# A change to a kernel

A Trainium2 kernel in raw Bass. Each change is traced through the code before it is run; then its result is given, and at the end why.

## The inputs

From the reference program:

~~~python
kernel_name = 'mk_lm_tower_d2_tok_ids1024_r4_830126'
~~~

The reference program's inputs, by name, type and shape:

~~~text
x: int32 [16, 128]
L0_tok_domain_map: int32 [50257]
L0_tok_emb_table: float32 [50257, 256]
L0_tok_W_exp: float32 [8, 32, 256]
L0_tok_W_proj: float32 [8, 256, 32]
L0_attn_in_proj_weight: float32 [3072, 256]
L0_attn_in_proj_bias: float32 [3072]
L0_attn_out_proj_weight: float32 [256, 1024]
L0_attn_out_proj_bias: float32 [256]
L0_ffn_gate_w: float32 [256, 8]
L0_ffn_gate_b: float32 [8]
L0_ffn_sw1: float32 [256, 256]
L0_ffn_sb1: float32 [256]
L0_ffn_sw2: float32 [256, 256]
L0_ffn_sb2: float32 [256]
L0_ffn_w1: float32 [8, 256, 256]
L0_ffn_b1: float32 [8, 256]
L0_ffn_w2: float32 [8, 256, 256]
L0_ffn_b2: float32 [8, 256]
L1_attn_pos: float32 [511, 1, 256]
L1_attn_in_proj_weight: float32 [768, 256]
L1_attn_in_proj_bias: float32 [768]
L1_attn_pos_proj_weight: float32 [256, 256]
L1_attn_pos_proj_bias: float32 [256]
L1_attn_out_proj_weight: float32 [256, 256]
L1_attn_out_proj_bias: float32 [256]
L1_attn_r_w_bias: float32 [16, 16]
L1_attn_r_r_bias: float32 [16, 16]
L1_ffn_router_w1: float32 [256, 128]
L1_ffn_router_w2: float32 [128, 16]
L1_ffn_w1: float32 [16, 256, 512]
L1_ffn_w2: float32 [16, 256, 512]
L1_ffn_w3: float32 [16, 512, 256]
~~~

## The kernel

This version passes the check below. Parts that the changes do not touch are left out, as marked.

~~~python
from contextlib import ExitStack
import concourse.bass as bass
import numpy as np
from concourse import mybir
F32 = mybir.dt.float32
F32R = mybir.dt.float32r
BF16 = mybir.dt.bfloat16
I32 = mybir.dt.int32
U32 = mybir.dt.uint32
ALU = mybir.AluOpType
ACT = mybir.ActivationFunctionType
X = mybir.AxisListType.X
P = 128
S = 16
F = 256
K = F // P
T = S * P
GB = P // S
NG = P // GB
BANK = 512
CH = T // BANK
EPS = 1e-5
NDOM, DEXP = 8, 32
H0, D0 = 16, 64
# ... lines 25 to 27 left out
H1, D1 = 16, 16
HG = 4
VW1 = D1 + 1
NPOS = 2 * S - 1
E1, FF1, CAP = 16, 512, 64
RH = 128
M1 = FF1 // P
def wait(engine, sem, value):
    if isinstance(value, int) and value <= 0:
        return
    engine.wait_ge(sem, value)
def three(hi_l, lo_l, hi_r, lo_r):
    return [(hi_l, hi_r), (hi_l, lo_r), (lo_l, hi_r)]
def accumulate(pe, out, pairs, first=True, last=True):
    for n, (lhs, rhs) in enumerate(pairs):
        mm = pe.matmul(out, lhs, rhs, start=first and n == 0, stop=last and n == len(pairs) - 1)
    return mm
class Chain:
    def __init__(self, engine, sem):
        self.engine, self.sem, self.n = engine, sem, 0
# ... lines 48 to 53 left out
class Space:
    def __init__(self, nc, ctx, stage):
        self.nc, self.ctx, self.stage, self.sems = nc, ctx, stage, []
    def sb(self, name, shape, dt=F32):
        return self.ctx.enter_context(self.nc.sbuf_tensor(f"{self.stage}_{name}", shape, dt))
    def ps(self, name, shape, dt=F32):
        return self.ctx.enter_context(self.nc.psum_tensor(f"{self.stage}_{name}", shape, dt))
    def sem(self, name):
        self.sems.append(self.nc.alloc_semaphore(f"{self.stage}_{name}"))
        return self.sems[-1]
# ... lines 64 to 68 left out
        sp = Space(nc, ctx, "const")
# ... lines 70 to 95 left out
def build_tokens(nc, c, h, ids_d, dmap_d, emb_d, wexp_d, wproj_d):
    with ExitStack() as ctx:
        sp = Space(nc, ctx, "tok")
# ... lines 99 to 101 left out
        keep = sp.sb("keep", [P, S, NDOM])
# ... lines 103 to 105 left out
        kept = [sp.sb(f"kept{i}", [P, F]) for i in range(2)]
# ... lines 107 to 202 left out
class Norm:
    def __init__(self, sp, c, h, x_hi, x_lo, grouped, bank, keep=None):
        self.c, self.h, self.x_hi, self.x_lo, self.grouped, self.keep = c, h, x_hi, x_lo, grouped, keep
# ... lines 206 to 210 left out
        self.xn = sp.sb("ln_xn", [P, 4, F])
        self.bank = bank
        self.stats_ok, self.mv_ok, self.var_ok = sp.sem("ln_stats_ok"), sp.sem("ln_mv_ok"), sp.sem("ln_var_ok")
# ... lines 214 to 220 stand in the diff
        return x[:, :, s * P:(s + 1) * P].rearrange("p k (g c) -> p k g c", c=GB)
    def turned_bank(self, s):
        return self.bank[s % 2][:, 0:F].rearrange("p (k g c) -> p k g c", k=K, c=GB)
    def vector(self, dve):
# ... lines 225 to 234 left out
        for s in range(S + 1):
# ... lines 236 to 243 stand in the diff
                z = s - 1
                dve.wait_ge(self.hi_ok, z + 1)
# ... lines 246 to 256 stand in the diff
        for s in range(S):
# ... lines 258 to 264 stand in the diff
            wait(pe, self.lo_ok, s - 1)
            for k in range(K):
                mm = pe.transpose(self.bank[s % 2][:, k * P:(k + 1) * P],
                                  self.xn[:, s % 4, k * P:(k + 1) * P], self.c["ident"][:])
            mm.then_inc(self.turned, 1)
def build_attention0(nc, c, h, w_d, bqk_d, bv_d, wo_d, bo_d):
    with ExitStack() as ctx:
        sp = Space(nc, ctx, "a0")
        x_hi, x_lo = sp.sb("x_hi", [P, K, T], F32R), sp.sb("x_lo", [P, K, T], F32R)
# ... lines 274 to 277 left out
        bv = sp.sb("bv", [P, H0 * D0])
        bo = sp.sb("bo", [P, F])
        wo = sp.sb("wo", [P, PAIRS, F])
# ... lines 281 to 287 stand in the diff
        o = [sp.sb(f"o{i}", [P, NG, P]) for i in range(2)]
        ot_hi, ot_lo = sp.sb("ot_hi", [P, T], F32R), sp.sb("ot_lo", [P, T], F32R)
        p_s = [sp.ps(f"p_s{i}", [P, BANK]) for i in range(2)]
        p_t, p_o = sp.ps("p_t", [P, BANK]), sp.ps("p_o", [P, BANK])
        p_qk, p_v = sp.ps("p_qk", [P, BANK]), sp.ps("p_v", [P, BANK])
        p_out = [sp.ps(f"p_out{i}", [P, BANK]) for i in range(2)]
        norm = Norm(sp, c, h, x_hi, x_lo, True, p_out)
# ... lines 295 to 300 left out
        v_made, v_copied = sp.sem("v_made"), sp.sem("v_copied")
        scored, top_ok, shifted, exped = sp.sem("scored"), sp.sem("top_ok"), sp.sem("shifted"), sp.sem("exped")
        turned, t_copied = sp.sem("turned"), sp.sem("t_copied")
        valued, inv_ok, o_ok = sp.sem("valued"), sp.sem("inv_ok"), sp.sem("o_ok")
# ... lines 305 to 307 left out
        def run(engine, unit):
            unit(-1, 1, project=True, attend=False, finish=False)
            unit(0, 0, project=True, attend=True, finish=False)
            unit(1, 1, project=True, attend=True, finish=True)
            with engine.Fori(1, PAIRS // 2 - 1) as i:
                unit(2 * i, 0, project=True, attend=True, finish=True)
                unit(2 * i + 1, 1, project=True, attend=True, finish=True)
            unit(PAIRS - 2, 0, project=True, attend=True, finish=True)
# ... lines 316 to 324 stand in the diff
            return bank[:].rearrange("p (g t c) -> p g t c", t=S, c=GB)
        @block.sync
        def _(sync):
            for p in range(2):
                sync.dma_start(w_raw[p][:], w_d[p]).then_inc(w_in[p], 16)
            for dst, src in ((bqk[:], bqk_d), (bv[:], bv_d[0:1].partition_broadcast(P)),
                             (bo[:], bo_d[0:1].partition_broadcast(P)), (wo[:], wo_d)):
                sync.dma_start(dst, src).then_inc(small_in, 16)
# ... lines 333 to 336 left out
        def _(pool):
            for i in range(2):
                pool.memset(v[i][:, :, :, D0:VW0], 1.0).then_inc(ones_ok, 1)
            pool.wait_ge(norm.xn_ok, S)
# ... lines 341 to 344 left out
        def _(pe):
# ... lines 346 to 348 left out
            def project_qk(p, j):
# ... lines 350 to 353 left out
                accumulate(pe, p_qk[:], [t for k in range(K) for t in three(
                    w_hi[:, k, cols], w_lo[:, k, cols], x_hi[:, k, toks], x_lo[:, k, toks])]).then_inc(qk_made, 1)
            def project_v(p, j):
                wait(pe, v_copied, 8 * p + j)
# ... lines 358 to 362 left out
            def project_out(p, q):
# ... lines 364 to 367 left out
                for t in range(2):
                    toks = slice((2 * q + t) * P, (2 * q + t + 1) * P)
                    mm = accumulate(pe, p_out[q % 2][:, t * F:(t + 1) * F],
                                    three(ot_hi[:, toks], ot_lo[:, toks], wo_hi[:], wo_lo[:]))
                mm.then_inc(out_made, 1)
            def unit(p, par, project, attend, finish):
# ... lines 374 to 389 stand in the diff
                        mm.then_inc(valued, 1)
                    if finish and j < 4:
                        pe.wait_ge(o_ok, 8 * p - 3 + j)
# ... lines 393 to 422 left out
        def _(act):
            norm.scalar(act)
            act.wait_ge(small_in, 64)
            def unit(p, par, project, attend, finish):
                if project:
# ... lines 428 to 430 left out
                    act.copy(w_hi[:], w_raw[1 - par][:]).then_inc(w_hi_ok, 1)
                    act.copy(bias[:], bqk[:, p + 1, :] if isinstance(p, int) else
                             bqk[:, bass.ds(p + 1, 1), :].squeeze(1)).then_inc(bias_ok, 1)
# ... lines 434 to 442 stand in the diff
                        wait(act, out_made, 8 * p - 8)
                        act.copy(ungrouped(ot_hi, j), out_view(p_out[j % 2])).then_inc(ot_hi_ok, 1)
                    if finish and j == 2:
                        act.copy(wo_hi[:], wo[:, p - 1, :] if isinstance(p, int) else
# ... lines 447 to 453 stand in the diff
                        wait(act, scored, 8 * p)
# ... lines 455 to 460 left out
        def _(dve):
            norm.vector(dve)
# ... lines 463 to 469 stand in the diff
                                  b.rearrange("p (e d) -> p e d", e=2).unsqueeze(1).to_broadcast([P, 2, 2, D0]),
                                  ALU.add).then_inc(v_copied, 1)
            def unit(p, par, project, attend, finish):
                if project:
                    dve.wait_ge(w_hi_ok, p + 2)
                    dve.tensor_tensor(w_lo[:], w_raw[1 - par][:], w_hi[:].bitcast(F32), ALU.subtract)\
                        .then_inc(w_lo_ok, 1)
# ... lines 477 to 489 stand in the diff
                    if attend:
                        ps = p_s[j % 2][:].rearrange("p (n c) -> p n c", n=4)
# ... lines 492 to 499 stand in the diff
                        dve.tensor_tensor(ungrouped(ot_lo, j), out_view(p_out[j % 2]),
                                          ungrouped(ot_hi, j).bitcast(F32), ALU.subtract)\
                            .then_inc(ot_lo_ok, 1)
                    if finish and j == 2:
# ... lines 504 to 512 stand in the diff
                            dve.wait_ge(out_made, 8 * p - 8 + q + 1)
# ... lines 514 to 519 left out
def build_ffn0(nc, c, h, gate_d, gate_b_d, w_d, b1_d, b2_d):
    NE = E0 + 1
    with ExitStack() as ctx:
        sp = Space(nc, ctx, "f0")
        x_hi, x_lo = sp.sb("x_hi", [P, K, T], F32R), sp.sb("x_lo", [P, K, T], F32R)
# ... lines 525 to 530 left out
        logit, prob = sp.sb("logit", [P, S, E0]), sp.sb("prob", [P, S, E0])
# ... lines 532 to 543 left out
        p_y = [sp.ps(f"p_y{i}", [P, BANK]) for i in range(2)]
        p_misc = [sp.ps(f"p_misc{i}", [P, BANK]) for i in range(2)]
        norm = Norm(sp, c, h, x_hi, x_lo, False, p_misc)
# ... lines 547 to 744 left out
def build_attention1(nc, c, h, wqk_d, bqk_d, wv_d, bv_d, pos_d, wp_d, bp_d, rw_d, rr_d, wo_d, bo_d):
    STEPS = 4 * HG
    JOBS = 12
    with ExitStack() as ctx:
        sp = Space(nc, ctx, "a1")
        x_hi, x_lo = sp.sb("x_hi", [P, K, T], F32R), sp.sb("x_lo", [P, K, T], F32R)
# ... lines 751 to 759 left out
        bq_rr, rw_rr = sp.sb("bq_rr", [P, HG]), sp.sb("rw_rr", [P, HG])
        p_t = sp.sb("p_t", [P, HG, NPOS + 1])
        shift = [sp.sb(f"shift{i}", [P, S, P]) for i in range(2)]
        hot = sp.sb("hot", [P, P])
        q0 = sp.sb("q_rr", [P, T])
# ... lines 765 to 771 stand in the diff
        o = sp.sb("o", [P, NG, F])
        p_s = [sp.ps(f"p_s{i}", [P, BANK]) for i in range(2)]
        p_turn, p_o = sp.ps("p_turn", [P, BANK]), sp.ps("p_o", [P, BANK])
        p_work = [sp.ps(f"p_work{i}", [P, BANK]) for i in range(2)]
        p_out = [sp.ps(f"p_out{i}", [P, BANK]) for i in range(2)]
        norm = Norm(sp, c, h, x_hi, x_lo, True, p_out)
# ... lines 778 to 783 left out
        scored, top_ok, shifted, exped = sp.sem("scored"), sp.sem("top_ok"), sp.sem("shifted"), sp.sem("exped")
        turned, t_copied = sp.sem("turned"), sp.sem("t_copied")
        valued, inv_ok, o_ok = sp.sem("valued"), sp.sem("inv_ok"), sp.sem("o_ok")
# ... lines 787 to 840 left out
        def _(pe):
# ... lines 842 to 858 left out
            def project(u, i):
# ... lines 860 to 867 left out
                else:
# ... lines 869 to 871 left out
                    for t in range(4):
                        time = 4 * (i - 4) + t
                        mm = pe.matmul(bank[:, t * P:(t + 1) * P], shift[u % 2][:, time, :],
                                       at_time(q0, time),
# ... lines 876 to 893 stand in the diff
                if r is not None:
                    pe.wait_ge(o_ok, min(STEPS * HG, 32 * (r // 4 + 1)) if r // 4 == 0 else 60 + r % 4 + 1)
# ... lines 896 to 925 left out
        def _(act):
            act.wait_ge(small_in, N_SMALL)
            act.copy(wv_hi[:], wv[:]).then_inc(const_hi, 1)
            act.copy(wo_hi[:], wo[:]).then_inc(const_hi, 1)
            norm.scalar(act)
            act.wait_ge(bias_ok, 2)
            def cut(u):
                act.wait_ge(w_in[u % 2], 16 * (u // 2 + 1))
                wait(act, work_made, job(u - 1, 0) if u >= 2 else 0)
                act.copy(wqk_hi[u % 2][:], wqk[u % 2][:]).then_inc(w_hi_ok, 1)
# ... lines 936 to 945 stand in the diff
                    act.wait_ge(o_turned, r + 1)
# ... lines 947 to 953 stand in the diff
# ... lines 954 to 961 left out
        def _(dve):
            dve.wait_ge(small_in, N_SMALL)
            dve.tensor_tensor(bq_rr[:], bqk[:, :, 0], rr[:], ALU.add).then_inc(bias_ok, 1)
            dve.tensor_tensor(rw_rr[:], rw[:], rr[:], ALU.subtract).then_inc(bias_ok, 1)
            dve.wait_ge(pos_made, 1)
            dve.tensor_tensor(p_t[:], p_work[0][:, 0:HG * (NPOS + 1)].rearrange("p (u r) -> p u r", u=HG),
                              bp[:].unsqueeze(2).to_broadcast([P, HG, NPOS + 1]), ALU.add).then_inc(pos_ok, 1)
            dve.wait_ge(const_hi, 2)
            dve.tensor_tensor(wv_lo[:], wv[:], wv_hi[:].bitcast(F32), ALU.subtract).then_inc(const_lo, 1)
            dve.tensor_tensor(wo_lo[:], wo[:], wo_hi[:].bitcast(F32), ALU.subtract).then_inc(const_lo, 1)
# ... lines 972 to 975 left out
            for i in range(NV):
                dve.wait_ge(work_made, i + 1)
                dve.tensor_tensor(v[:, 2 * i:2 * i + 2, :, 0:D1],
                                  p_work[i % 2][:].rearrange("p (g e d) -> p g e d", g=2, e=H1),
                                  bv[:].rearrange("p (e d) -> p e d", e=H1).unsqueeze(1)
                                  .to_broadcast([P, 2, H1, D1]), ALU.add).then_inc(work_free[i % 2], 1)
            def fill_shift(u):
                if u >= 2:
                    dve.wait_ge(work_made, job(u - 2, 8))
                for n in range(4):
                    rows = slice(32 * n, 32 * n + 32)
                    src = p_t[rows, u, :]
                    part = list(src.ap[0])
                    window = bass.AP(src.tensor, src.offset + S - 1, [part, [-1, S], [1, S]])
                    dve.tensor_copy(shift[u % 2][rows, :, 32 * n + D1:32 * n + 2 * D1], window).then_inc(shift_ok, 1)
            def step(u, j, g):
                if u < HG - 1 and j == 0:
                    dve.wait_ge(w_hi_ok, u + 2)
# ... lines 994 to 1005 stand in the diff
                    ps = p_s[g % 2][:].rearrange("p (n c) -> p n c", n=4)
# ... lines 1007 to 1014 stand in the diff
                    dve.wait_ge(ot_hi_ok, r + 1)
                    dve.tensor_tensor(ungrouped(x_lo, r), out_view(p_out[r % 2]), ungrouped(x_hi, r).bitcast(F32),
                                      ALU.subtract).then_inc(ot_lo_ok, 1)
                if u < HG - 1 and 4 <= j < 8:
                    n = job(u + 1, j)
                    dve.wait_ge(work_made, n + 1)
                    if u >= 1:
                        dve.wait_ge(scored, STEPS * u)
# ... lines 1023 to 1028 left out
                if u < HG - 1 and 8 <= j < 12:
                    n = job(u + 1, j)
                    dve.wait_ge(work_made, n + 1)
                    if u >= 1:
                        dve.wait_ge(scored, STEPS * u)
# ... lines 1034 to 1040 left out
            for i in range(S // 2):
                dve.wait_ge(out_made, i + 1)
# ... lines 1043 to 1049 stand in the diff
        x_hi, x_lo = sp.sb("x_hi", [P, K, T], F32R), sp.sb("x_lo", [P, K, T], F32R)
# ... lines 1051 to 1054 left out
        prob, best = sp.sb("prob", [P, HALVES, P]), sp.sb("best", [P, HALVES, CAP])
        best_i = sp.sb("best_i", [P, HALVES, CAP], U32)
        row = sp.sb("row", [P, HALVES])
        twice = sp.sb("twice", [P, 2, HALVES, 2, CAP])
# ... lines 1059 to 1065 stand in the diff
        shifted, exped, steps = sp.sem("shifted"), sp.sem("exped"), sp.sem("steps")
        none_ok = sp.sem("none_ok")
        twice_ok, slots_made, slots_ok = sp.sem("twice_ok"), sp.sem("slots_made"), sp.sem("slots_ok")
        block = ctx.enter_context(nc.Block())
# ... lines 1070 to 1075 stand in the diff
            sync.dma_start(r2[:], r2_d).then_inc(small_in, 16)
        @block.tensor
        def _(pe):
            norm.tensor(pe)
            pe.wait_ge(r1_lo_ok, 1)
            pe.wait_ge(norm.lo_ok, S)
            for i in range(CH):
                toks = slice(i * BANK, (i + 1) * BANK)
                wait(pe, act1_ok, i - 1)
                accumulate(pe, p_r1[i % 2][:], [t for k in range(K) for t in three(
                    r1_hi[:, k, :], r1_lo[:, k, :], x_hi[:, k, toks], x_lo[:, k, toks])]).then_inc(r1_made, 1)
# ... lines 1087 to 1113 left out
        def _(dve):
# ... lines 1115 to 1142 left out
            dve.tensor_copy(twice[:, 0], best[:].unsqueeze(2).to_broadcast(both)).then_inc(twice_ok, 1)
            dve.tensor_copy(twice[:, 1], best_i[:].unsqueeze(2).to_broadcast(both)).then_inc(twice_ok, 1)
            dve.wait_ge(slots_made, 1)
            dve.wait_ge(none_ok, 1)
            for odd in range(2):
                rows = slice(CAP * odd, CAP * odd + CAP)
                src = p_slot[rows, :].rearrange("p (a b odd e) -> p a b odd e", a=2, odd=2, e=E1)
                dve.tensor_copy(slot_w[rows, :, :], src[:, 0, :, odd, :]).then_inc(slots_ok, 1)
                dve.tensor_copy(slot_i[rows, :, :].rearrange("p (b odd) e -> p b odd e", odd=2)[:, :, odd, :],
                                src[:, 1, :, odd, :]).then_inc(slots_ok, 1)
    sp.close()
def build_ffn1(nc, c, h, r1_d, r2_d, w12_d, w3_d):
# ... lines 1155 to 1163 stand in the diff
        w12_hi = [sp.sb(f"w12_hi{i}", [P, 2, K, FF1], F32R) for i in range(2)]
        w12_lo = [sp.sb(f"w12_lo{i}", [P, 2, K, FF1], F32R) for i in range(2)]
        w3_hi = [sp.sb(f"w3_hi{i}", [P, M1, F], F32R) for i in range(2)]
        w3_lo = [sp.sb(f"w3_lo{i}", [P, M1, F], F32R) for i in range(2)]
# ... lines 1168 to 1174 stand in the diff
        hid = [sp.sb(f"hid{i}", [P, BANK]) for i in range(2)]
        hid_hi, hid_lo = sp.sb("hid_hi", [P, M1, BANK], F32R), sp.sb("hid_lo", [P, M1, BANK], F32R)
        y_hi, y_lo = sp.sb("y_hi", [P, 4, F], F32R), sp.sb("y_lo", [P, 4, F], F32R)
        p_gate = [sp.ps(f"p_gate{i}", [P, BANK]) for i in range(2)]
        p_value = [sp.ps(f"p_value{i}", [P, BANK]) for i in range(2)]
        p_y = [sp.ps(f"p_y{i}", [P, BANK]) for i in range(2)]
        p_take, p_put = sp.ps("p_take", [P, BANK]), sp.ps("p_put", [P, BANK])
        w12_in, w3_in = sp.sem("w12_in"), sp.sem("w3_in")
        w_hi_ok, w_lo_ok = sp.sem("w_hi_ok"), sp.sem("w_lo_ok")
# ... lines 1184 to 1190 stand in the diff
        put_made, added = sp.sem("put_made"), sp.sem("added")
        block = ctx.enter_context(nc.Block())
        def run(engine, expert):
            expert(0, 0, False, True)
            with engine.Fori(0, (E1 - 2) // 2) as i:
# ... lines 1196 to 1201 stand in the diff
        def _(sync):
# ... lines 1203 to 1209 left out
        def _(pool):
            def build_put(e, par):
# ... lines 1212 to 1214 left out
                for s in range(S):
                    if s >= NB and s % 2 == 0 and not (isinstance(e, int) and e < 2):
                        pool.wait_ge(put_made, 8 * e - 12 + (s - NB) // 2 + 1)
                        pool.sem_inc(put_begun, 1)
                    pool.tensor_scalar(put[par][:, s, :], c["iota_p"][:], place[par][:, s:s + 1], None,
                                       ALU.is_equal).then_inc(put_ok, 1)
# ... lines 1221 to 1225 left out
        @block.tensor
        def _(pe):
# ... lines 1228 to 1247 stand in the diff
                pe.wait_ge(y_lo_ok, 4 * m + q + 1)
                wait(pe, added, 4 * m + q)
                for odd in range(2):
                    mm = accumulate(pe, p_put[:, odd * F:(odd + 1) * F],
                                    [(put[par][:, 2 * (4 * cc + q) + odd, :], y[:, q, :]) for y in (y_hi, y_lo)])
                mm.then_inc(put_made, 1)
            def expand(par, cc, n, f, a, bank, free, made):
                wait(pe, free, 4 * n + f - 1)
                cols = slice(f * P, (f + 1) * P)
                accumulate(pe, bank[f % 2][:], [t for k in range(K) for t in three(
                    w12_hi[par][:, a, k, cols], w12_lo[par][:, a, k, cols],
                    xe[cc][0][:, k, :], xe[cc][1][:, k, :])]).then_inc(made, 1)
            def reduce(par, q, fs, last):
# ... lines 1261 to 1271 stand in the diff
                        if cc == 1:
                            put_back(e, par, 0, f)
# ... lines 1274 to 1300 stand in the diff
        @block.scalar
        def _(act):
            def cut(e, par, i):
                act.wait_ge(w3_in if i == 2 else w12_in, 16 * e + 16)
                wait(act, y_made, 8 * (e - 1))
                if i < 2:
                    act.copy(w12_hi[par][:, i], w12[:, i]).then_inc(w_hi_ok, 1)
                else:
# ... lines 1309 to 1322 stand in the diff
                    for f in range(M1):
                        act.wait_ge(gate_made, 4 * n + f + 1)
                        wait(act, hid_ok, 4 * n + f - 1)
# ... lines 1326 to 1335 stand in the diff
                    for q in range(4):
# ... lines 1337 to 1343 stand in the diff
            for i in range(3):
# ... lines 1345 to 1352 stand in the diff
            def cut(e, par, i):
# ... lines 1354 to 1356 left out
                dve.tensor_tensor(lo, raw, hi.bitcast(F32), ALU.subtract).then_inc(w_lo_ok, 1)
            def take_slots(e, par):
                wait(dve, y_hi_ok, 8 * (e - 1))
                wait(dve, y_lo_ok, 8 * (e - 1))
# ... lines 1361 to 1366 stand in the diff
                wait(dve, added, 4 * m + q)
                dve.tensor_tensor(h[:, s:s + 2, :], h[:, s:s + 2, :], p_put[:].rearrange("p (b f) -> p b f", b=2),
                                  ALU.add).then_inc(added, 1)
            def expert(e, par, before, more):
                for cc in range(2):
# ... lines 1372 to 1374 left out
                    for f in range(M1):
# ... lines 1376 to 1382 left out
                        dve.tensor_tensor(hid[f % 2][:], p_value[f % 2][:], silu[f % 2][:], ALU.mult)\
# ... lines 1384 to 1395 stand in the diff
            dve.tensor_copy(ident_r[:], c["ident"][:]).then_inc(ident_ok, 1)
# ... lines 1397 to 1402 stand in the diff
def build(nc, a, out):
    with ExitStack() as ctx:
        sp = Space(nc, ctx, "all")
        h = sp.sb("h", [P, S, F])
        c = {
            "ident": sp.sb("ident", [P, P]),
# ... lines 1409 to 1492 left out
~~~

## The check

Each version is built for the chip and then run in the instruction-level simulator with its race detector on. The run must end, and the outputs must be finite and agree with the reference within bounds. A version can fail by a data race, a semaphore race, a deadlock, NaN or inf, wrong values, a read of memory that it has not written, or a refusal by the build. The simulator fills memory that was never written with NaN and refuses most reads of bytes that still belong to an earlier tile.

## Change 1, to the kernel above

~~~diff
--- before.py
+++ after.py
@@ -214,7 +214,9 @@
         self.std_ok, self.rstd_ok = sp.sem("ln_std_ok"), sp.sem("ln_rstd_ok")
         self.xn_ok, self.turned = sp.sem("ln_xn_ok"), sp.sem("ln_turned")
         self.hi_ok, self.lo_ok = sp.sem("ln_hi_ok"), sp.sem("ln_lo_ok")
-        self.kept_hi, self.kept_lo = sp.sem("ln_kept_hi"), sp.sem("ln_kept_lo")
+        if keep:
+            self.rest = sp.sb("ln_rest", [P, 4, F])
+            self.kept, self.rest_ok, self.kept3 = sp.sem("ln_kept"), sp.sem("ln_rest_ok"), sp.sem("ln_kept3")
     def columns(self, x, s):
         if self.grouped:
             return group_view(x)[:, :, :, s, :]
@@ -236,8 +238,7 @@
             if s < S:
                 wait(dve, self.turned, s - 3)
                 if self.keep:
-                    wait(dve, self.kept_hi, s - 3)
-                    wait(dve, self.kept_lo, s - 3)
+                    wait(dve, self.rest_ok, s - 3)
                 dve.tensor_scalar(self.xn[:, s % 4, :], self.h[:, s, :], self.mv[:, s, 0:1],
                                   self.rstd[:, s:s + 1], ALU.subtract, ALU.mult).then_inc(self.xn_ok, 1)
             if s >= 1:
@@ -246,11 +247,24 @@
                 dve.tensor_tensor(self.columns(self.x_lo, z), self.turned_bank(z),
                                   self.columns(self.x_hi, z).bitcast(F32), ALU.subtract)\
                     .then_inc(self.lo_ok, 1)
-                if self.keep:
-                    dve.wait_ge(self.kept_hi, z + 1)
-                    dve.tensor_tensor(self.keep[1][:, z, :], self.xn[:, z % 4, :],
-                                      self.keep[0][:, z, :].bitcast(F32), ALU.subtract)\
-                        .then_inc(self.kept_lo, 1)
+                if self.keep and z >= 2:
+                    self.third(dve, z - 2)
+        if self.keep:
+            for z in (S - 2, S - 1):
+                self.third(dve, z)
+    def third(self, dve, s):
+        dve.wait_ge(self.kept, min(2 * s + 3, 2 * S))
+        dve.tensor_tensor(self.keep[2][:, s, :], self.rest[:, s % 4, :], self.keep[1][:, s, :], ALU.subtract)\
+            .then_inc(self.kept3, 1)
+    def second(self, act, s):
+        act.wait_ge(self.rest_ok, s + 1)
+        act.copy(self.keep[1][:, s, :], self.rest[:, s % 4, :]).then_inc(self.kept, 1)
+    def gpsimd(self, pool):
+        for s in range(S):
+            pool.wait_ge(self.kept, 2 * s + 1 if s == 0 else 2 * s)
+            wait(pool, self.kept3, s - 3)
+            pool.tensor_tensor(self.rest[:, s % 4, :], self.xn[:, s % 4, :], self.keep[0][:, s, :], ALU.subtract)\
+                .then_inc(self.rest_ok, 1)
     def scalar(self, act):
         act.wait_ge(self.var_ok, 1)
         act.activation(self.std[:], self.var[:], ACT.Sqrt).then_inc(self.std_ok, 1)
@@ -258,7 +272,11 @@
             act.wait_ge(self.turned, s + 1)
             act.copy(self.columns(self.x_hi, s), self.turned_bank(s)).then_inc(self.hi_ok, 1)
             if self.keep:
-                act.copy(self.keep[0][:, s, :], self.xn[:, s % 4, :]).then_inc(self.kept_hi, 1)
+                act.copy(self.keep[0][:, s, :], self.xn[:, s % 4, :]).then_inc(self.kept, 1)
+                if s >= 1:
+                    self.second(act, s - 1)
+        if self.keep:
+            self.second(act, S - 1)
     def tensor(self, pe):
         for s in range(S):
             pe.wait_ge(self.xn_ok, s + 1)
@@ -281,7 +299,7 @@
         wo_hi, wo_lo = sp.sb("wo_hi", [P, F], F32R), sp.sb("wo_lo", [P, F], F32R)
         q_k = [sp.sb(f"q_k{i}", [P, 2, T]) for i in range(2)]
         v = [sp.sb(f"v{i}", [P, NG, 2, VW0]) for i in range(2)]
-        prob = [sp.sb(f"prob{i}", [P, 4, P]) for i in range(2)]
+        prob = [sp.sb(f"prob{i}", [P, 4, P]) for i in range(4)]
         prob_t = [sp.sb(f"prob_t{i}", [P, 4, P]) for i in range(2)]
         top = [sp.sb(f"top{i}", [P, 4]) for i in range(2)]
         inv = [sp.sb(f"inv{i}", [P, 4]) for i in range(2)]
@@ -316,9 +334,9 @@
             unit(PAIRS - 1, 1, project=False, attend=True, finish=True)
             unit(PAIRS, 0, project=False, attend=False, finish=True)
         def turns(j, attend, finish):
-            return (attend and j >= 1) or (finish and j == 0)
+            return (attend and j >= 2) or (finish and j < 2)
         def values(j, attend, finish):
-            return (attend and j >= 2) or (finish and j < 2)
+            return (attend and j >= 3) or (finish and j < 3)
         def ungrouped(x, j):
             return x[:].rearrange("p (t g c) -> p g t c", t=S, g=NG)[:, 4 * j:4 * j + 4, :, :]
         def out_view(bank):
@@ -374,16 +392,16 @@
                 for j in range(8):
                     g = 8 * p + j
                     if turns(j, attend, finish):
-                        pe.wait_ge(exped, g)
-                        wait(pe, t_copied, g - 1)
+                        pe.wait_ge(exped, g - 1)
+                        wait(pe, t_copied, g - 2)
                         for n in range(4):
-                            mm = pe.transpose(p_t[:, n * P:(n + 1) * P], prob[(j - 1) % 2][:, n, :], c["ident"][:])
+                            mm = pe.transpose(p_t[:, n * P:(n + 1) * P], prob[(j - 2) % 4][:, n, :], c["ident"][:])
                         mm.then_inc(turned, 1)
                     if values(j, attend, finish):
-                        jj, vp = (j - 2) % 8, par if j >= 2 else 1 - par
-                        pe.wait_ge(t_copied, g - 1)
-                        pe.wait_ge(v_copied, 8 * p + (8 if j >= 2 else 0))
-                        wait(pe, o_ok, g - 2)
+                        jj, vp = (j - 3) % 8, par if j >= 3 else 1 - par
+                        pe.wait_ge(t_copied, g - 2)
+                        pe.wait_ge(v_copied, 8 * p + (8 if j >= 3 else 0))
+                        wait(pe, o_ok, g - 3)
                         for n in range(4):
                             mm = pe.matmul(p_o[:, n * VW0:(n + 1) * VW0], prob_t[jj % 2][:, n, :],
                                            v[vp][:, 4 * (jj % 4) + n, jj // 4, :], start=True, stop=True)
@@ -434,9 +452,9 @@
                 for j in range(8):
                     g = 8 * p + j
                     if turns(j, attend, finish):
-                        act.wait_ge(turned, g)
-                        wait(act, valued, g - 2)
-                        act.copy(prob_t[(j - 1) % 2][:], p_t[:].rearrange("p (n c) -> p n c", n=4))\
+                        act.wait_ge(turned, g - 1)
+                        wait(act, valued, g - 3)
+                        act.copy(prob_t[j % 2][:], p_t[:].rearrange("p (n c) -> p n c", n=4))\
                             .then_inc(t_copied, 1)
                     if finish and j < 4:
                         act.wait_ge(o_turned, 4 * p - 4 + j + 1)
@@ -447,7 +465,7 @@
                                  wo[:, bass.ds(p - 1, 1), :].squeeze(1)).then_inc(wo_hi_ok, 1)
                     if attend:
                         act.wait_ge(shifted, g + 1)
-                        act.activation(prob[j % 2][:], prob[j % 2][:], ACT.Exp, scale=float(D0) ** -0.5)\
+                        act.activation(prob[j % 4][:], prob[j % 4][:], ACT.Exp, scale=float(D0) ** -0.5)\
                             .then_inc(exped, 1)
                     if project:
                         act.wait_ge(qk_made, 8 * (p + 1) + j + 1)
@@ -463,7 +481,7 @@
             dve.wait_ge(small_in, 64)
             def copy_v(p, par, j):
                 dve.wait_ge(v_made, 8 * p + j + 1)
-                wait(dve, valued, 8 * (p - 1))
+                wait(dve, valued, 8 * p - 11 + j // 2)
                 b = bv[:, bass.ds(p * P, P)] if not isinstance(p, int) else bv[:, p * P:(p + 1) * P]
                 dve.tensor_tensor(v[par][:, 2 * j:2 * j + 2, :, 0:D0],
                                   p_v[:, 0:2 * P].rearrange("p (g e d) -> p g e d", g=2, e=2),
@@ -477,13 +495,13 @@
                 for j in range(8):
                     g = 8 * p + j
                     if values(j, attend, finish):
-                        jj, op = (j - 2) % 8, par if j >= 2 else 1 - par
-                        dve.wait_ge(valued, g - 1)
-                        if j == 2:
+                        jj, op = (j - 3) % 8, par if j >= 3 else 1 - par
+                        dve.wait_ge(valued, g - 2)
+                        if j == 3:
                             wait(dve, o_turned, 4 * p - 4)
                         po = p_o[:, 0:4 * VW0].rearrange("p (n d) -> p n d", n=4)
                         dve.reciprocal(inv[j % 2][:], po[:, :, D0]).then_inc(inv_ok, 1)
-                        dve.wait_ge(inv_ok, g - 1)
+                        dve.wait_ge(inv_ok, g - 2)
                         dve.tensor_tensor(o[op][:, 4 * (jj % 4):4 * (jj % 4) + 4, (jj // 4) * D0:(jj // 4 + 1) * D0],
                                           po[:, :, 0:D0], inv[j % 2][:].unsqueeze(2).to_broadcast([P, 4, D0]),
                                           ALU.mult).then_inc(o_ok, 1)
@@ -492,8 +510,8 @@
                         dve.wait_ge(scored, g + 1)
                         dve.tensor_reduce(top[j % 2][:], ps, axis=X, op=ALU.max).then_inc(top_ok, 1)
                         dve.wait_ge(top_ok, g + 1)
-                        wait(dve, turned, g - 1)
-                        dve.tensor_tensor(prob[j % 2][:], ps, top[j % 2][:].unsqueeze(2).to_broadcast([P, 4, P]),
+                        wait(dve, turned, g - 3)
+                        dve.tensor_tensor(prob[j % 4][:], ps, top[j % 2][:].unsqueeze(2).to_broadcast([P, 4, P]),
                                           ALU.subtract).then_inc(shifted, 1)
                     if finish and j < 4:
                         dve.wait_ge(ot_hi_ok, 4 * p - 4 + j + 1)
@@ -504,9 +522,7 @@
                         w = wo[:, p - 1, :] if isinstance(p, int) else wo[:, bass.ds(p - 1, 1), :].squeeze(1)
                         dve.wait_ge(wo_hi_ok, p)
                         dve.tensor_tensor(wo_lo[:], w, wo_hi[:].bitcast(F32), ALU.subtract).then_inc(wo_lo_ok, 1)
-                    if project and j == 1:
-                        copy_v(p + 1, 1 - par, 0)
-                    if project and j >= 1:
+                    if project:
                         copy_v(p + 1, 1 - par, j)
                     if finish and j >= 4:
                         for q in (2 * (j - 4), 2 * (j - 4) + 1):
@@ -765,7 +781,7 @@
         q = [sp.sb(f"q_all{i}", [P, T]) for i in range(2)]
         k1 = [sp.sb(f"k{i}", [P, T]) for i in range(2)]
         v = sp.sb("v", [P, NG, H1, VW1])
-        prob = [sp.sb(f"prob{i}", [P, 4, P]) for i in range(2)]
+        prob = [sp.sb(f"prob{i}", [P, 4, P]) for i in range(3)]
         prob_t = [sp.sb(f"prob_t{i}", [P, 4, P]) for i in range(2)]
         top = [sp.sb(f"top{i}", [P, 4]) for i in range(2)]
         inv = [sp.sb(f"inv{i}", [P, 4]) for i in range(2)]
@@ -876,18 +892,18 @@
                                        start=True, stop=True)
                 mm.then_inc(work_made, 1)
             def step(u, j, g):
-                if 1 <= g <= STEPS * HG:
-                    pe.wait_ge(exped, g)
-                    wait(pe, t_copied, g - 1)
+                if 2 <= g <= STEPS * HG + 1:
+                    pe.wait_ge(exped, g - 1)
+                    wait(pe, t_copied, g - 2)
                     for n in range(4):
-                        mm = pe.transpose(p_turn[:, n * P:(n + 1) * P], prob[(g - 1) % 2][:, n, :], c["ident"][:])
+                        mm = pe.transpose(p_turn[:, n * P:(n + 1) * P], prob[(g - 2) % 3][:, n, :], c["ident"][:])
                     mm.then_inc(turned, 1)
-                if 2 <= g <= STEPS * HG + 1:
-                    head, b = (g - 2) // 4, (g - 2) % 4
-                    pe.wait_ge(t_copied, g - 1)
-                    wait(pe, o_ok, g - 2)
+                if 3 <= g <= STEPS * HG + 2:
+                    head, b = (g - 3) // 4, (g - 3) % 4
+                    pe.wait_ge(t_copied, g - 2)
+                    wait(pe, o_ok, g - 3)
                     for n in range(4):
-                        mm = pe.matmul(p_o[:, n * VW1:(n + 1) * VW1], prob_t[g % 2][:, n, :],
+                        mm = pe.matmul(p_o[:, n * VW1:(n + 1) * VW1], prob_t[(g - 3) % 2][:, n, :],
                                        v[:, 4 * b + n, head, :], start=True, stop=True)
                     mm.then_inc(valued, 1)
                 r = outs(u, j)
@@ -936,10 +952,10 @@
             def step(u, j, g):
                 if u < HG - 1 and j == 0:
                     cut(u + 1)
-                if 1 <= g <= STEPS * HG:
-                    act.wait_ge(turned, g)
-                    wait(act, valued, g - 2)
-                    act.copy(prob_t[(g - 1) % 2][:], p_turn[:].rearrange("p (n c) -> p n c", n=4))\
+                if 2 <= g <= STEPS * HG + 1:
+                    act.wait_ge(turned, g - 1)
+                    wait(act, valued, g - 3)
+                    act.copy(prob_t[g % 2][:], p_turn[:].rearrange("p (n c) -> p n c", n=4))\
                         .then_inc(t_copied, 1)
                 r = outs(u, j)
                 if r is not None:
@@ -947,7 +963,7 @@
                     act.copy(ungrouped(x_hi, r), out_view(p_out[r % 2])).then_inc(ot_hi_ok, 1)
                 if 0 <= u < HG:
                     act.wait_ge(shifted, g + 1)
-                    act.activation(prob[g % 2][:], prob[g % 2][:], ACT.Exp, scale=float(D1) ** -0.5)\
+                    act.activation(prob[g % 3][:], prob[g % 3][:], ACT.Exp, scale=float(D1) ** -0.5)\
                         .then_inc(exped, 1)
                 if u < HG - 1 and j < 4:
                     n = job(u + 1, j)
@@ -994,12 +1010,12 @@
                     dve.tensor_tensor(wqk_lo[(u + 1) % 2][:], wqk[(u + 1) % 2][:],
                                       wqk_hi[(u + 1) % 2][:].bitcast(F32), ALU.subtract).then_inc(w_lo_ok, 1)
                     fill_shift(u + 1)
-                if 2 <= g <= STEPS * HG + 1:
-                    head, b = (g - 2) // 4, (g - 2) % 4
-                    dve.wait_ge(valued, g - 1)
+                if 3 <= g <= STEPS * HG + 2:
+                    head, b = (g - 3) // 4, (g - 3) % 4
+                    dve.wait_ge(valued, g - 2)
                     po = p_o[:, 0:4 * VW1].rearrange("p (n d) -> p n d", n=4)
                     dve.reciprocal(inv[g % 2][:], po[:, :, D1]).then_inc(inv_ok, 1)
-                    dve.wait_ge(inv_ok, g - 1)
+                    dve.wait_ge(inv_ok, g - 2)
                     dve.tensor_tensor(o[:, 4 * b:4 * b + 4, head * D1:(head + 1) * D1], po[:, :, 0:D1],
                                       inv[g % 2][:].unsqueeze(2).to_broadcast([P, 4, D1]), ALU.mult).then_inc(o_ok, 1)
                 if 0 <= u < HG:
@@ -1007,8 +1023,8 @@
                     dve.wait_ge(scored, g + 1)
                     dve.tensor_reduce(top[g % 2][:], ps, axis=X, op=ALU.max).then_inc(top_ok, 1)
                     dve.wait_ge(top_ok, g + 1)
-                    wait(dve, turned, g - 1)
-                    dve.tensor_tensor(prob[g % 2][:], ps, top[g % 2][:].unsqueeze(2).to_broadcast([P, 4, P]),
+                    wait(dve, turned, g - 2)
+                    dve.tensor_tensor(prob[g % 3][:], ps, top[g % 2][:].unsqueeze(2).to_broadcast([P, 4, P]),
                                       ALU.subtract).then_inc(shifted, 1)
                 r = outs(u, j)
                 if r is not None:
@@ -1043,7 +1059,7 @@
                 dve.tensor_tensor(h[:, 2 * i:2 * i + 2, :], h[:, 2 * i:2 * i + 2, :],
                                   p_out[i % 2][:].rearrange("p (t f) -> p t f", t=2), ALU.add).then_inc(out_added, 1)
     sp.close()
-def build_router(nc, c, h, xn_hi, xn_lo, slot_i, slot_w, r1_d, r2_d):
+def build_router(nc, c, h, xn, slot_i, slot_w, r1_d, r2_d):
     HALVES = S * E1 // P
     with ExitStack() as ctx:
         sp = Space(nc, ctx, "router")
@@ -1059,7 +1075,7 @@
         p_norm = [sp.ps(f"p_norm{i}", [P, BANK]) for i in range(2)]
         p_r1 = [sp.ps(f"p_r1{i}", [P, BANK]) for i in range(2)]
         p_logit, p_rows, p_slot = sp.ps("p_logit", [P, BANK]), sp.ps("p_rows", [P, BANK]), sp.ps("p_slot", [P, BANK])
-        norm = Norm(sp, c, h, x_hi, x_lo, False, p_norm, keep=(xn_hi, xn_lo))
+        norm = Norm(sp, c, h, x_hi, x_lo, False, p_norm, keep=xn)
         small_in, r1_hi_ok, r1_lo_ok = sp.sem("small_in"), sp.sem("r1_hi_ok"), sp.sem("r1_lo_ok")
         r1_made, act1_ok = sp.sem("r1_made"), sp.sem("act1_ok")
         logits_made, logits_ok, rows_made = sp.sem("logits_made"), sp.sem("logits_ok"), sp.sem("rows_made")
@@ -1070,6 +1086,7 @@
         @block.gpsimd
         def _(pool):
             pool.memset(slot_i[:], -1.0).then_inc(none_ok, 1)
+            norm.gpsimd(pool)
         @block.sync
         def _(sync):
             sync.dma_start(r1[:], r1_d).then_inc(small_in, 16)
@@ -1155,9 +1172,9 @@
     NB = S // 2
     with ExitStack() as outer:
         keep = Space(nc, outer, "f1")
-        xn_hi, xn_lo = keep.sb("xn_hi", [P, S, F], F32R), keep.sb("xn_lo", [P, S, F], F32R)
+        xn = [keep.sb(f"xn{i}", [P, S, F], BF16) for i in range(3)]
         slot_i, slot_w = keep.sb("slot_i", [P, S, E1]), keep.sb("slot_w", [P, NB, E1])
-        build_router(nc, c, h, xn_hi, xn_lo, slot_i, slot_w, r1_d, r2_d)
+        build_router(nc, c, h, xn, slot_i, slot_w, r1_d, r2_d)
         ctx = outer.enter_context(ExitStack())
         sp = Space(nc, ctx, "f1")
         w12, w3 = sp.sb("w12", [P, 2, K, FF1]), sp.sb("w3", [P, M1, F])
@@ -1168,7 +1185,7 @@
         put = [sp.sb(f"put{i}", [P, S, P], F32R) for i in range(2)]
         place = [sp.sb(f"place{i}", [P, S]) for i in range(2)]
         ident_r = sp.sb("ident_r", [P, P], F32R)
-        take = [sp.sb(f"take{i}", [P, S, CAP], F32R) for i in range(2)]
+        take = [sp.sb(f"take{i}", [P, S, CAP], BF16) for i in range(2)]
         weight = [sp.sb(f"weight{i}", [P, NB]) for i in range(2)]
         xe = [[sp.sb(f"xe{i}{z}", [P, K, BANK], F32R) for z in ("hi", "lo")] for i in range(2)]
         silu = [sp.sb(f"silu{i}", [P, BANK]) for i in range(2)]
@@ -1184,7 +1201,7 @@
         put_begun = sp.sem("put_begun")
         put_ok, take_made, take_ok = sp.sem("put_ok"), sp.sem("take_made"), sp.sem("take_ok")
         weight_ok, ident_ok = sp.sem("weight_ok"), sp.sem("ident_ok")
-        taken, xe_ok = sp.sem("taken"), sp.sem("xe_ok")
+        taken, xe_hi_ok, xe_lo_ok = sp.sem("taken"), sp.sem("xe_hi_ok"), sp.sem("xe_lo_ok")
         gate_made, value_made = sp.sem("gate_made"), sp.sem("value_made")
         silu_ok, hid_ok, hid_hi_ok, hid_lo_ok = sp.sem("silu_ok"), sp.sem("hid_ok"), sp.sem("hid_hi_ok"), sp.sem("hid_lo_ok")
         y_made, y_hi_ok, y_lo_ok = sp.sem("y_made"), sp.sem("y_hi_ok"), sp.sem("y_lo_ok")
@@ -1196,6 +1213,8 @@
                 expert(2 * i + 1, 1, True, True)
                 expert(2 * i + 2, 0, True, True)
             expert(E1 - 1, 1, True, False)
+        def y_bank(q):
+            return p_y[q % 2][:, (q // 2) * F:(q // 2 + 1) * F]
         def column(x, e):
             return x[:, :, e:e + 1] if isinstance(e, int) else x[:, :, bass.ds(e, 1)]
         @block.sync
@@ -1228,20 +1247,20 @@
             def turn_put(e, par, i):
                 n = 2 * e + i
                 pe.wait_ge(put_ok, S * e + S)
-                wait(pe, xe_ok, 8 * e)
+                wait(pe, xe_lo_ok, 4 * e)
                 wait(pe, take_ok, n)
                 for b in range(4):
                     mm = accumulate(pe, p_take[:, b * P:(b + 1) * P],
                                     [(put[par][:, 2 * (4 * i + b) + odd, :], ident_r[:]) for odd in range(2)])
                 mm.then_inc(take_made, 1)
-            def take_tiles(e, par, cc, f):
+            def take_tiles(e, par, cc, k):
                 n = 2 * e + cc
                 pe.wait_ge(take_ok, 2 * e + 2)
-                wait(pe, xe_ok, 4 * n + f)
-                src, k = (xn_hi, xn_lo)[f % 2], f // 2
+                wait(pe, xe_lo_ok, 2 * n + k)
                 for b in range(NB):
-                    mm = pe.matmul(p_take[:, b * CAP:(b + 1) * CAP], src[:, NB * cc + b, k * P:(k + 1) * P],
-                                   take[par][:, NB * cc + b, :], start=True, stop=True)
+                    mm = accumulate(pe, p_take[:, b * CAP:(b + 1) * CAP],
+                                    [(part[:, NB * cc + b, k * P:(k + 1) * P], take[par][:, NB * cc + b, :])
+                                     for part in xn])
                 mm.then_inc(taken, 1)
             def put_back(e, par, cc, q):
                 m = 2 * e + cc
@@ -1261,11 +1280,11 @@
                 pairs = [t for f in fs for t in three(
                     hid_hi[:, f, q * P:(q + 1) * P], hid_lo[:, f, q * P:(q + 1) * P],
                     w3_hi[par][:, f, :], w3_lo[par][:, f, :])]
-                return accumulate(pe, p_y[q % 2][:, 0:F], pairs, first=fs[0] == 0, last=last)
+                return accumulate(pe, y_bank(q), pairs, first=fs[0] == 0, last=last)
             def expert(e, par, before, more):
                 for cc in range(2):
                     n = 2 * e + cc
-                    pe.wait_ge(xe_ok, 4 * n + 4)
+                    pe.wait_ge(xe_lo_ok, 2 * n + 2)
                     pe.wait_ge(w_lo_ok, 3 * e + 3)
                     for f in range(M1):
                         expand(par, cc, n, f, 0, p_gate, silu_ok, gate_made)
@@ -1274,27 +1293,26 @@
                         elif before:
                             put_back(e - 1, 1 - par, 1, f)
                         expand(par, cc, n, f, 1, p_value, hid_ok, value_made)
-                        if cc == 0:
-                            take_tiles(e, par, 1, f)
-                        elif more:
-                            take_tiles(e + 1, 1 - par, 0, f)
+                        if cc == 0 and f % 2:
+                            take_tiles(e, par, 1, f // 2)
+                        elif more and f % 2:
+                            take_tiles(e + 1, 1 - par, 0, f // 2)
+                    wait(pe, y_lo_ok, 4 * n)
                     for q in range(2):
-                        wait(pe, y_lo_ok, 4 * n + q - 1)
                         pe.wait_ge(hid_lo_ok, 4 * n + 3)
                         reduce(par, q, (0, 1, 2), False)
                     pe.wait_ge(hid_lo_ok, 4 * n + 4)
                     for q in range(2):
                         reduce(par, q, (3,), True).then_inc(y_made, 1)
                     for q in range(2, 4):
-                        pe.wait_ge(y_lo_ok, 4 * n + q - 1)
                         reduce(par, q, (0, 1, 2, 3), True).then_inc(y_made, 1)
                         if cc == 0 and more:
                             turn_put(e + 1, 1 - par, q - 2)
             pe.wait_ge(ident_ok, 1)
             for i in range(2):
                 turn_put(0, 0, i)
-            for f in range(4):
-                take_tiles(0, 0, 0, f)
+            for k in range(K):
+                take_tiles(0, 0, 0, k)
             run(pe, expert)
             for q in range(4):
                 put_back(E1 - 1, 1, 1, q)
@@ -1309,14 +1327,14 @@
                     act.copy(w3_hi[par][:], w3[:]).then_inc(w_hi_ok, 1)
             def copy_take(e, par, i):
                 act.wait_ge(take_made, 2 * e + i + 1)
-                wait(act, taken, 8 * (e - 1))
+                wait(act, taken, 4 * (e - 1))
                 act.copy(take[par][:, NB * i:NB * (i + 1), :], p_take[:].rearrange("p (b c) -> p b c", c=CAP))\
                     .then_inc(take_ok, 1)
-            def copy_xe(e, cc, f):
+            def copy_xe(e, cc, k):
                 n = 2 * e + cc
-                act.wait_ge(taken, 4 * n + f + 1)
+                act.wait_ge(taken, 2 * n + k + 1)
                 wait(act, value_made, 4 * (n - 1))
-                act.copy(xe[cc][f % 2][:, f // 2, :], p_take[:]).then_inc(xe_ok, 1)
+                act.copy(xe[cc][0][:, k, :], p_take[:]).then_inc(xe_hi_ok, 1)
             def expert(e, par, before, more):
                 for cc in range(2):
                     n = 2 * e + cc
@@ -1326,10 +1344,10 @@
                         act.activation(silu[f % 2][:], p_gate[f % 2][:], ACT.Silu).then_inc(silu_ok, 1)
                         if cc == 0 and more and f >= 1:
                             cut(e + 1, 1 - par, f - 1)
-                        if cc == 0:
-                            copy_xe(e, 1, f)
-                        elif more:
-                            copy_xe(e + 1, 0, f)
+                        if cc == 0 and f % 2:
+                            copy_xe(e, 1, f // 2)
+                        elif more and f % 2:
+                            copy_xe(e + 1, 0, f // 2)
                         act.wait_ge(hid_ok, 4 * n + f + 1)
                         wait(act, y_made, 4 * n)
                         act.copy(hid_hi[:, f, :], hid[f % 2][:]).then_inc(hid_hi_ok, 1)
@@ -1337,7 +1355,7 @@
                         act.wait_ge(y_made, 4 * n + q + 1)
                         act.wait_ge(weight_ok, 2 * e + 1)
                         wait(act, put_made, 4 * n - 3 + q)
-                        act.activation(y_hi[:, q, :], p_y[q % 2][:, 0:F], ACT.Copy,
+                        act.activation(y_hi[:, q, :], y_bank(q), ACT.Copy,
                                        scale=weight[par][:, 4 * cc + q:4 * cc + q + 1]).then_inc(y_hi_ok, 1)
                         if cc == 0 and more and q >= 2:
                             copy_take(e + 1, 1 - par, q - 2)
@@ -1345,8 +1363,8 @@
                 cut(0, 0, i)
             for i in range(2):
                 copy_take(0, 0, i)
-            for f in range(4):
-                copy_xe(0, 0, f)
+            for k in range(K):
+                copy_xe(0, 0, k)
             run(act, expert)
         @block.vector
         def _(dve):
@@ -1361,6 +1379,11 @@
                 wait(dve, put_ok, S * (e - 1))
                 dve.tensor_copy(weight[par][:].unsqueeze(2), column(slot_w, e)).then_inc(weight_ok, 1)
                 dve.tensor_copy(place[par][:].unsqueeze(2), column(slot_i, e)).then_inc(weight_ok, 1)
+            def cut_xe(e, cc, k):
+                n = 2 * e + cc
+                dve.wait_ge(xe_hi_ok, 2 * n + k + 1)
+                dve.tensor_tensor(xe[cc][1][:, k, :], p_take[:], xe[cc][0][:, k, :].bitcast(F32), ALU.subtract)\
+                    .then_inc(xe_lo_ok, 1)
             def add(cc, m, q):
                 s = 2 * (4 * cc + q)
                 dve.wait_ge(put_made, 4 * m + q + 1)
@@ -1384,12 +1407,16 @@
                             .then_inc(hid_ok, 1)
                         if cc == 0 and more and f >= 1:
                             cut(e + 1, 1 - par, f - 1)
+                        if cc == 0 and f % 2:
+                            cut_xe(e, 1, f // 2)
+                        elif more and f % 2:
+                            cut_xe(e + 1, 0, f // 2)
                         dve.wait_ge(hid_hi_ok, 4 * n + f + 1)
                         dve.tensor_tensor(hid_lo[:, f, :], hid[f % 2][:], hid_hi[:, f, :].bitcast(F32),
                                           ALU.subtract).then_inc(hid_lo_ok, 1)
                     for q in range(4):
                         dve.wait_ge(y_hi_ok, 4 * n + q + 1)
-                        dve.scalar_tensor_tensor(y_lo[:, q, :], p_y[q % 2][:, 0:F],
+                        dve.scalar_tensor_tensor(y_lo[:, q, :], y_bank(q),
                                                  weight[par][:, 4 * cc + q:4 * cc + q + 1],
                                                  y_hi[:, q, :].bitcast(F32), ALU.mult, ALU.subtract)\
                             .then_inc(y_lo_ok, 1)
@@ -1397,6 +1424,8 @@
             take_slots(0, 0)
             for i in range(3):
                 cut(0, 0, i)
+            for k in range(K):
+                cut_xe(0, 0, k)
             run(dve, expert)
             for q in range(4):
                 add(1, 2 * E1 - 1, q)
~~~

### Trace

1. Hunks in order.
- `Norm.__init__`: drops `kept_hi`/`kept_lo`; under `keep` adds `ln_rest` and semaphores `kept`, `rest_ok`, `kept3`.
- `Norm.vector`, `third`, `second`, `gpsimd`, `scalar`: split `xn` into three BF16 parts over ScalarE, GpSimd and VectorE.
- Attention 0: `prob` goes from 2 to 4 slots; turn and value stages are one step later; `copy_v` gets a finer wait and runs at every j.
- Attention 1: `prob` goes from 2 to 3 slots with the same delay.
- Router: `keep=xn`; the pool runs `norm.gpsimd`.
- FFN 1: `xn` is three BF16 tensors and `take` is BF16; `xe_ok` becomes `xe_hi_ok`/`xe_lo_ok`; `take_tiles` accumulates three parts; `y_bank` places q=0,2 in `p_y[0]` and q=1,3 in `p_y[1]`, and waits on `y_lo_ok` change.

2. Norm counts. ScalarE increments `kept` in this order: copy 0 gives 1, copy 1 gives 2, second 0 gives 3, copy 2 gives 4, second 1 gives 5. So copy s ends at 2s (1 for s=0), and second s ends at 2s+3; second 14 gives 31 and second 15 gives 32. The pool waits for `2 * s + 1 if s == 0 else 2 * s`, and `third` for `min(2 * s + 3, 2 * S)`. Both match. Only ScalarE increments `kept`.

3. Can an `xn` or `rest` slot be overwritten early? `xn[s % 4]` waits for `rest_ok` s-3, so rest s-4 is done; that followed copy s-4, and `turned` covers the transpose. `rest[s % 4]` waits for `kept3` s-3, so third s-4 is done, which itself followed second s-4. Closed by those waits.

4. Can the norm stall? Take s=8. VectorE needs `rest_ok` 5 (rest 4), which needs `kept` 8 and `kept3` 1. Third 0 ran at iteration 3. In iteration 8 third 5 needs second 5, after copy 6, whose `turned` 7 needs xn 6, issued two iterations before. It moves forward. Router operands: GpSimd reads and writes SBUF only, and the BF16 residuals are exact in fp32.

5. Attention 0, g=8p+j. Turn reads tile g-2 at `prob[(j - 2) % 4]`; for j=0,1 that is slot 2,3, which j=6,7 of the previous unit wrote. It waits for `exped` g-1, correct. The writer of `prob[j % 4]` waits for `turned` g-3, so tile g-4 is turned. `prob_t[j % 2]` holds tile g-2 and waits for `valued` g-3 (tile g-4). Values use tile g-3 with `t_copied` g-2 and `o_ok` g-3. All agree. `o[op]` is first written for a new pair at j=3, where `o_turned` 4p-4 is required. The last unit (attend False) turns at j<2 and values at j<3, which finishes tile 8·PAIRS-1.

6. `copy_v`: for pair p the slot held pair p-2. Copy j writes groups 2j and 2j+1, read by tiles jj=j//2 and 4+j//2; the later one completes at 8(p-2)+5+j//2 = 8p-11+j//2, exactly the wait. For p=0,1 the value is at most 0. During unit p-1, step j, the PE has reached 8(p-1)+j-2, at least 8(p-1)-3+j//2, so no cycle is visible. `pe.wait_ge(o_ok, 8 * p - 3 + j)` is met by VectorE step j-1. The place of `project_v` in the PE stream is left out, but the operations that VectorE performs before `copy_v` at j=0 cover the PE waits printed.

7. Attention 1: turn tile g-2 at `prob[(g - 2) % 3]`, rewrite after `turned` g-2 (tile g-3), `prob_t[g % 2]` written for tile g-2 and read as `(g - 3) % 2` one step later. The chain now ends at g=66. `o_ok` 60+r%4+1 needs tile 60+r%4, at step 63+r%4. The placement of `outs` and the step count are left out; outputs overwrite `x_hi`, so they come late.

8. FFN 1 gather. `take_tiles` for k writes all of `p_take` after `xe_lo_ok` 2n+k: the previous tile was read by ScalarE, then by VectorE after `xe_hi_ok`. `turn_put(e)` waits for `xe_lo_ok` 4e, all of expert e-1. `copy_take` waits for `taken` 4(e-1), the last use in expert e-2. `copy_xe` waits for `value_made` 4(n-1), and `cut_xe` inherits it through `xe_hi_ok`. Each 64-column group is finished before the next starts, so a cleared bit in the bank does no harm. Three BF16 parts times a 0/1 `take` add up in fp32 PSUM. Both operands are BF16. Good.

9. `y_bank`: q=0 is bank `p_y[0]` columns 0..255, q=2 is the same bank, columns 256..511; q=1 and q=3 share `p_y[1]`. Before, `pe.wait_ge(y_lo_ok, 4 * n + q - 1)` held q=2 until VectorE had read q=0. That line is removed; only `wait(pe, y_lo_ok, 4 * n)` ahead of q=0 remains, which covers the previous n. What orders q=2 after the readers of q=0?
Take n=0. PE: q=0 finishes, `y_made` 1; q=1 finishes, `y_made` 2; then `reduce(par, 2, (0, 1, 2, 3), True)` starts at once with hid and weights already waited for. ScalarE: `act.wait_ge(y_made, 1)`, then reads `y_bank(0)`. VectorE then reads `y_bank(0)` for `y_lo`. Neither read precedes q=2 by any semaphore: the PE's next `y_lo_ok` wait comes at 4(n+1) or in `put_back`, both later. `turn_put` after q=2 is later too.
So TensorE writes partitions 0..127 of bank `p_y[0]` while ScalarE or VectorE reads the other half. The bytes are disjoint, but the Trainium skill's PSUM page says that two engines on the same bank and quadrant at once raise `PSUM_COLLISION`, disjoint columns included, and that guards must be by bank.

10. Could timing keep them apart? After q=1's three closing matmuls q=2's twelve follow directly, while ScalarE's read and then VectorE's read of q=0 start only after `y_made` 1. They overlap. q=3 against the readers of q=1 in `p_y[1]` is alike. Column halves do not interfere in values: q=2's start clears bits only, after q=0's group has ended.

11. Space: `xn` falls from 32 to 24 KiB and `take` from 8 to 4 KiB; `ln_rest` adds 4 KiB in the router, attention 0 adds 4 KiB and attention 1 2 KiB. The totals cannot be formed from the printed lines.

12. Weighing: counts in the norm, attentions and gather agree. The one fault found is the removed `y_lo_ok` wait with two q halves in one bank, an unordered PE write against ScalarE and VectorE reads, met in expert 0 of FFN 1. The forecast is a race report for a PSUM bank conflict there; the residual doubt is whether disjoint columns are treated as conflicting.

Verdict before the run: it fails with a data race (chance of passing: 27 in 100).

### Result

The version failed with a data race.

~~~text
PsumBankConflict: PSUM bank conflict (core 0): Activation READ(f1_p_y0) and the earlier PE WRITE(f1_p_y0) both use PSUM bank 4, partitions 0-31, and nothing orders them: the earlier instruction is PE instruction #5738 and engine Activation is only synchronized with PE instructions through #5723.
Prior Instruction I-11978 :  PE Matmult out=[dt.float32@f1_p_y0_set+256:[[512, 128], [1, 256]]] in=[dt.float32r@f1_w3_hi0_set+768:[[1024, 128], [1, 256]], dt.float32r@f1_hid_lo_set+1792:[[2048, 128], [1, 128]]] start_tensor_calc=False stop_tensor_calc=True tile_size=(128, 128) tile_position=(0, 0)  update:S[f1_y_made]++1
Current Instruction I-13517 : ACT Activation wait:S[f1_weight_ok]>=1 out=[dt.float32r@f1_y_hi_set:[[1024, 128], [1, 256]]] in=[dt.float32@f1_p_y0_set:[[512, 128], [1, 256]], 0, dt.float32@f1_weight0_set:[[8, 128], [1, 1]], 0] func=ActivationFunctionType.Copy  update:S[f1_y_hi_ok]++1
~~~

## Trying a fix

Step 9 of the trace found this. PE #5738 is the closing q=2 matmul, writing `f1_p_y0` from +256; the Activation read is `y_bank(0)` for `y_hi`, ordered only through #5723. The removed `y_lo_ok` wait must return before q=2 and q=3.

~~~diff
--- before.py
+++ after.py
@@ -1306,4 +1306,5 @@
                         reduce(par, q, (3,), True).then_inc(y_made, 1)
                     for q in range(2, 4):
+                        pe.wait_ge(y_lo_ok, 4 * n + q - 1)
                         reduce(par, q, (0, 1, 2, 3), True).then_inc(y_made, 1)
                         if cc == 0 and more:
~~~

Count 4n+1 puts q=2 after both readers of q=0, and 4n+2 puts q=3 after those of q=1. The kept wait for 4n guards the next pass. Both counts need only `y_made` 4n+2 and earlier puts, so no cycle appears, and no space is added. A later fault in FFN 1, hidden by this stop, is the remaining risk; the gather counts agree. Chance of passing: 89 in 100.

The patched version passed the check.

The pass confirms that the restored counts order both shared banks as the check requires, and the check reports no deadlock and no second fault; the version was not run on a chip. The patch cures the fault and gives up the overlap of q=2 and q=3 with the readers of the other half; `y_bank` stays. "need only `y_made` 4n+2 and earlier puts" is false: ScalarE also waits for `weight_ok` 2e+1.

## Why change 1 failed

The deciding rule is by bank and partitions, not by columns: the message applies it so, and the Trainium skill's PSUM page says two engines in one bank and quadrant collide even at disjoint columns. Before the change, `pe.wait_ge(y_lo_ok, 4 * n + q - 1)` protected these lines. By that page a chip raises `PSUM_COLLISION` and readers mostly get wrong data where the accesses overlap in time; here overlap is likely (not run).

The trace in hindsight. The forecast was right, and step 9 decided it: it asked what orders q=2 after q=0's readers, and found the removed `y_lo_ok` wait. Of the pairs it named, the message shows the ScalarE read; VectorE's read of q=0, and q=3 against q=1, were not reported.

Recounted, these hold: `kept` at 2s and 2s+3, 8p-11+j//2, g=66, the twelve matmuls of q=2 and the space changes.

The result settles step 12's doubt whether disjoint columns count as a conflict: they do. Step 6 rested on left-out PE lines, step 7 on left-out `outs` and step count, and step 11 on totals that cannot be formed; the patched version passed with all of those parts as they were. Step 10's "They overlap" is a timing estimate, which the message does not measure.

To carry over. When a change splits one PSUM bank into column halves and drops the wait that guarded it, check every two accesses to that bank by different engines that share a 32-partition quadrant, reads and writes alike and whatever their columns: something must order them.
